# A change to a kernel

A Trainium2 kernel in raw Bass. Each change is traced through the code before it is run; then its result is given, and at the end why.

## The inputs

From the reference program:

~~~python
kernel_name = 'mk_flamingo_gated_d1_seqx_r8_8b3bd0'
~~~

The reference program's inputs, by name, type and shape:

~~~text
x: float32 [2, 256, 256]
ctx_512: float32 [2, 512, 64]
g_xattn: float32 [1]
g_ffn: float32 [1]
L0_xattn_Wq: float32 [256, 256]
L0_xattn_Wkv_expand: float32 [512, 64]
L0_xattn_Wout: float32 [256, 256]
L0_ffn_router_weight: float32 [64, 256]
L0_ffn_gate_up_proj: float32 [64, 256, 192]
L0_ffn_down_proj: float32 [64, 96, 256]
~~~

## The kernel

This version passes the check below. Parts that the changes do not touch are left out, as marked.

~~~python
from contextlib import ExitStack
import concourse.bass as bass
from concourse import mybir
ALU = mybir.AluOpType
ACT = mybir.ActivationFunctionType
AX = mybir.AxisListType
F32 = mybir.dt.float32
BF16 = mybir.dt.bfloat16
F32R = mybir.dt.float32r
U32 = mybir.dt.uint32
P = 128
B, S, H = 2, 256, 256
NH, HD, L = 16, 16, 64
E, I, TOPK, CAP = 64, 96, 8, 128
TILES = B * S // P
QT = S // P
KC = H // P
VW = HD + 1
HP = 32
HEADS = B * NH
EPS = 1e-5
BIG = 1e30
WORK = 4352
FAR = 16384
NO_TOKEN = 1024
IDS = 5
XE_RING = Y_RING = 4
UNROLL = 4
LOOKAHEAD = 8
EARLY = 40
CHUNK = 4
SCORES = 4
ROWS = TILES * TOPK
ADDS_FROM = EARLY + 4
TWO_ADDS_FROM = 56
# ... lines 36 to 39 left out
        self.static = isinstance(self.i, int)
    def plus(self, d):
        return Expert(self.i, self.slot + d)
    def from_(self, first):
        return not self.static or self.e >= first
    def exists(self):
        return not self.static or 0 <= self.e < E
def pipeline(eng, step):
    for s in range(-LOOKAHEAD, UNROLL):
        step(Expert(0, s), False)
    with eng.Fori(1, EARLY // UNROLL) as i:
        for u in range(UNROLL):
            step(Expert(i, u), False)
    for s in range(EARLY, EARLY + 2 * UNROLL):
        step(Expert(0, s), True)
    with eng.Fori(EARLY // UNROLL + 2, (E - LOOKAHEAD) // UNROLL) as i:
        for u in range(UNROLL):
            step(Expert(i, u), True)
    for s in range(E - LOOKAHEAD, E + 3):
        step(Expert(0, s), True)
def flamingo_moe(nc, x, ctx_kv, g_xattn, g_ffn, wq, wkv, wout, router, gate_up, down, out):
    with ExitStack() as stack:
        def sb(name, shape, dt=F32):
            return stack.enter_context(nc.sbuf_tensor(name, shape, dt))
        def sem(name):
            return stack.enter_context(nc.semaphore(name))
        bank = [stack.enter_context(nc.psum_tensor(f"bank{i}", [P, 512], F32)) for i in range(8)]
        xn2_dram = nc.dram_tensor("xn2_dram", (TILES * P, H), F32, kind="Internal").ap()
        ye_dram = nc.dram_tensor("ye_dram", (EARLY * CAP, H), F32, kind="Internal").ap()
        gate_w = sb("gate_w", [P, E, KC * 2 * I])
        down_w = sb("down_w", [I, E, H])
        x_sb = sb("x_sb", [P, TILES, H])
        xn = sb("xn", [P, TILES, H])
        ident = sb("ident", [P, P])
# ... lines 74 to 76 left out
        ones = sb("ones", [P, P], BF16)
        tokens = sb("tokens", [P, TILES * P])
        ids = sb("ids", [P, TILES, E, IDS], BF16)
        gates = sb("gates", [P, 2])
        tgates = sb("tgates", [P, 2])
        eps = sb("eps", [P, 1])
        stats = sb("stats", [P, TILES, 6])
        mv = sb("mv", [P, TILES, 2])
# ... lines 85 to 93 left out
        router_sb = sb("router_sb", [E, H])
        rT = sb("rT", [P, KC, E])
        expert_far = sb("expert_far", [P, EARLY])
        xe = sb("xe", [P, XE_RING, H])
# ... lines 98 to 100 left out
        work = sb("work", [P, WORK])
        def carver(tensor, words):
            used = [0]
            def take(n, dt=F32, parts=P):
                a = tensor[0:parts, used[0]:used[0] + n]
                used[0] += n
                assert used[0] <= words
                return a if dt == F32 else a.bitcast(dt)
            return take
        late = gate_w[:, EARLY:E, :].rearrange("p e n -> p (e n)")
        LATE = (E - EARLY) * KC * 2 * I
        take = carver(late, LATE)
        qT = take(4 * B * S).rearrange("p (g t) -> p g t", g=4)
        kT = take(4 * B * S).rearrange("p (g t) -> p g t", g=4)
        v_sb = take(TILES * NH * HP).rearrange("p (t h w) -> p t h w", t=TILES, w=HP)
        after_qkv = late[:, 4 * B * S * 2 + TILES * NH * HP:LATE]
        take = carver(after_qkv, 3072)
        xnT = take(KC * B * S).rearrange("p (k t) -> p k t", k=KC)
        wqT = take(KC * NH * HP).rearrange("p (k h d) -> p k h d", k=KC, d=HP)
        wkT = take(NH * HP, parts=L).rearrange("p (h d) -> p h d", d=HP)
        ctxT = take(B * S, parts=L)
        take = carver(after_qkv, 3072)
        score = [take(3 * P) for _ in range(SCORES)]
        probT = [take(3 * P) for _ in range(2)]
        take = carver(work, WORK)
        wq_sb = take(KC * H).rearrange("p (o i) -> p o i", o=KC)
        wkv_sb = take(4 * L).rearrange("p (r l) -> p r l", r=4)
        ctx_sb = take(TILES * L).rearrange("p (t l) -> p t l", t=TILES)
        wvT = take(H, parts=L)
        wout_sb = take(KC * H).rearrange("p (o i) -> p o i", o=KC)
        wout_pad = take(KC * NH * HP).rearrange("p (o h d) -> p o h d", o=KC, d=HP)
        woT = take(4 * H).rearrange("p (g n) -> p g n", g=4)
        take = carver(work, WORK)
        attT = take(4 * S).rearrange("p (g t) -> p g t", g=4)
        xn2T = [take(KC * P).rearrange("p (k t) -> p k t", k=KC) for _ in range(2)]
        take = carver(work, WORK)
# ... lines 137 to 152 left out
        C_EXPERTS = -(-ROWS * H // (KC * 2 * I))
        c_sb = gate_w[:, 0:C_EXPERTS, :].rearrange("p e n -> p (e n)")[:, 0:ROWS * H].rearrange(
            "p (r n) -> p r n", r=ROWS)
        x_in, wq_in, ctx_in, wkv_in, wout_in, router_in, gates_in = (
            sem(n) for n in ("x_in", "wq_in", "ctx_in", "wkv_in", "wout_in", "router_in", "gates_in"))
        gate_w_in, gate_w_late_in, down_w_in = sem("gate_w_in"), sem("gate_w_late_in"), sem("down_w_in")
        consts = sem("consts")
        turned = sem("turned")
        wqT_done, wkvT_done, ctxT_done, woT_done, rT_done = (
            sem(n) for n in ("wqT_done", "wkvT_done", "ctxT_done", "woT_done", "rT_done"))
        wout_padded = sem("wout_padded")
        xn_done, xnT_done = sem("xn_done"), sem("xnT_done")
        std_done, var_done = sem("std_done"), sem("var_done")
        k_mm, k_done, v_mm, v_done, q_mm, q_done = (
            sem(n) for n in ("k_mm", "k_done", "v_mm", "v_done", "q_mm", "q_done"))
        scored, masked, exped, probs_turned = (sem(n) for n in ("scored", "masked", "exped", "probs_turned"))
        inverted, scaled = sem("inverted"), sem("scaled")
        probT_act, probT_dve, pv_done = (sem(n) for n in ("probT_act", "probT_dve", "pv_done"))
# ... lines 171 to 184 left out
        c_cleared = sem("c_cleared")
        c_in = [sem(f"c_in{i}") for i in range(TILES)]
        added, out_done, stored = sem("added"), sem("out_done"), sem("stored")
        dve_step, act_step = sem("dve_step"), sem("act_step")
        n_consts = [0]
        x_tiles = x.rearrange("b (t p) h -> p (b t) h", p=P)
        out_tiles = out.rearrange("b (t p) h -> p (b t) h", p=P)
        block = stack.enter_context(nc.Block())
        @block.sync
        def _(sp):
            sp.dma_start(x_sb[:], x_tiles).then_inc(x_in, 16)
            sp.dma_start(wkv_sb, wkv.rearrange("(r p) l -> p r l", p=P)).then_inc(wkv_in, 16)
            for b in range(B):
                sp.dma_start(ctx_sb[:, QT * b:QT * b + QT, :],
                             ctx_kv[b, 0:S, :].rearrange("(t p) l -> p t l", p=P)).then_inc(ctx_in, 16)
            sp.dma_start(wq_sb, wq.rearrange("(o p) i -> p o i", p=P)).then_inc(wq_in, 16)
            sp.dma_start(gates[:, 0:1], g_xattn.partition_broadcast(P)).then_inc(gates_in, 16)
            sp.dma_start(gates[:, 1:2], g_ffn.partition_broadcast(P)).then_inc(gates_in, 16)
            sp.dma_start(wout_sb[:], wout.rearrange("(o p) i -> p o i", p=P)).then_inc(wout_in, 16)
            sp.dma_start(router_sb[:], router).then_inc(router_in, 16)
            def load_gate(e, signal):
                sp.dma_start(gate_w[:, e:e + CHUNK, :],
                             gate_up[e:e + CHUNK].rearrange("e (p c) f -> p e (c f)", c=KC)).then_inc(signal, 16)
            for e in range(0, E, CHUNK):
                if e < EARLY:
                    load_gate(e, gate_w_in)
                sp.dma_start(down_w[:, e:e + CHUNK, :],
                             down[e:e + CHUNK].rearrange("e i h -> i e h")).then_inc(down_w_in, 16)
            sp.wait_ge(pv_done, HEADS)
            for t in range(TILES):
                sp.wait_ge(xn2_done, t + 1)
                sp.dma_start(xn2_dram[t * P:t * P + P, :], xn[:, t, :]).then_inc(xn2_stored, 16)
            for e in range(EARLY, E, CHUNK):
                load_gate(e, gate_w_late_in)
            with sp.Fori(0, EARLY // UNROLL) as i:
                for u in range(UNROLL):
                    e = Expert(i, u)
                    sp.wait_ge(y_done, e.e + 1)
                    sp.dma_start(ye_dram.rearrange("(e s) h -> s e h", s=CAP)[:, bass.ds(e.e, 1), :]
                                 .rearrange("s a h -> s (a h)"), y_sb[u]).then_inc(y_out[u], 16)
            for t in range(TILES):
                sp.wait_ge(out_done, t + 1)
                sp.dma_start(out_tiles[:, t, :], xn[:, t, :]).then_inc(stored, 16)
            sp.wait_ge(stored, 16 * TILES)
        @block.gpsimd
        def _(pool):
            def const(ins):
                n_consts[0] += 1
                ins.then_inc(consts, 1)
            const(pool.memset(ident[:], 0.0))
            pool.wait_ge(consts, 1)
            const(pool.affine_select(out=ident[:], in_=ident[:], compare_op=ALU.not_equal, fill=1.0, base=0,
                                     pattern=[[-1, P]], channel_multiplier=1))
            const(pool.memset(wqT[:, :, :, HD:HP], 0.0))
            const(pool.memset(wkT[:, :, HD:HP], 0.0))
            const(pool.memset(v_sb[:, :, :, HD:HP], 0.0))
            const(pool.memset(wout_pad[:, :, :, HD:HP], 0.0))
            const(pool.memset(eps[:], EPS))
            const(pool.memset(mask[:], 0.0))
            pool.wait_ge(consts, n_consts[0])
            for c in (0, 2):
                const(pool.affine_select(out=mask[:, c * P:c * P + P], in_=mask[:, c * P:c * P + P],
                                         compare_op=ALU.is_ge, fill=BIG, base=0, pattern=[[-1, P]],
                                         channel_multiplier=1))
            pool.wait_ge(wout_in, 16)
            for o in range(KC):
                pool.tensor_copy(wout_pad[:, o, :, 0:HD],
                                 wout_sb[:, o, :].rearrange("p (h d) -> p h d", d=HD)).then_inc(wout_padded, 1)
            const(pool.memset(ones[:], 1.0))
            pool.wait_ge(consts, n_consts[0])
            const(pool.affine_select(out=earlier[:], in_=ones[:], compare_op=ALU.is_gt, fill=0.0, base=0,
                                     pattern=[[1, P]], channel_multiplier=-1))
            def count_up(out, pattern, base, per_partition):
                const(pool.iota(out, pattern=pattern, base=base, channel_multiplier=per_partition,
                                allow_small_or_imprecise_dtypes=True))
            count_up(slot1[:], [[1, P]], 1, 0)
            count_up(ids[:, :, :, 0], [[0, TILES], [0, E]], 0, 1)
            count_up(ids[:, :, :, 1], [[P, TILES], [0, E]], -NO_TOKEN, 0)
            count_up(tokens[:], [[1, TILES * P]], 0, 0)
            count_up(expert_far[:], [[-CAP, EARLY]], FAR, 0)
            const(pool.memset(xe[:], 0.0))
            pool.wait_ge(consts, n_consts[0])
            for n in range(HEADS):
                pool.wait_ge(inverted, n + 1)
                for qt, cols in enumerate((slice(0, P), slice(P, 3 * P))):
                    part = score[n % SCORES][:, cols]
                    pool.tensor_scalar(part, part, rrec[:, n, qt:qt + 1], 1.0, ALU.mult, ALU.mult).then_inc(scaled, 1)
            pool.wait_ge(xn2_stored, 16 * TILES)
            last_token, last_row = pool.to_reg(TILES * P - 1), pool.to_reg(EARLY * CAP - 1)
            def gather_tokens(e):
                pool.wait_ge(slots_done, e + 1)
                if e >= XE_RING:
                    pool.wait_ge(xe_turned, e - XE_RING + 1)
                pool.indirect_dma_start(
                    out=xe[:, e % XE_RING, :], out_offset=None, in_=xn2_dram,
                    in_offset=bass.IndirectOffsetOnAxis(ap=slot_token[:, e:e + 1], axis=0),
                    bounds_check=last_token, oob_is_err=False).then_inc(xe_in[e % XE_RING], 16)
            def gather_rows(c):
                if c == 0:
# ... lines 284 to 310 left out
        def _(pe):
            def turn_blocks(pairs, signal):
                for src, d in pairs:
                    k, m = src.shape
                    last = nc.tensor.transpose(d, src, ident[0:k, 0:k])
                last.then_inc(signal, 1)
            pe.wait_ge(consts, 2)
            pe.wait_ge(wkv_in, 16)
            turn_blocks([(wkv_sb[:, r, :], bank[1][0:L, r * P:r * P + P]) for r in range(4)], turned)
            pe.wait_ge(ctx_in, 32)
            turn_blocks([(ctx_sb[:, t, :], bank[2][0:L, t * P:t * P + P]) for t in range(TILES)], turned)
            pe.wait_ge(wq_in, 16)
            turn_blocks([(wq_sb[:, o, k * P:k * P + P], bank[0][:, (k * KC + o) * P:(k * KC + o + 1) * P])
                               for k in range(KC) for o in range(KC)], turned)
            pe.wait_ge(wkvT_done, 2)
            pe.wait_ge(ctxT_done, 1)
            pe.wait_ge(consts, n_consts[0])
            for g in range(4):
                nc.tensor.matmul(bank[4 + g][:], wkT[:, 4 * g:4 * g + 4, :].rearrange("p h d -> p (h d)"), ctxT,
                                 start=True, stop=True).then_inc(k_mm, 1)
            pe.wait_ge(xn_done, TILES)
            for k in range(KC):
                if k == 0:
                    pe.wait_ge(ctxT_done, 1)
                turn_blocks([(xn[:, t, k * P:k * P + P], bank[2 + k][:, t * P:t * P + P])
                                   for t in range(TILES)], turned)
            pe.wait_ge(wqT_done, 1)
            for t in range(TILES):
                last = nc.tensor.matmul(bank[t // 2][:, (t % 2) * H:(t % 2) * H + H], ctxT[:, t * P:t * P + P], wvT,
                                        start=True, stop=True)
                if t % 2:
                    last.then_inc(v_mm, 1)
            pe.wait_ge(xnT_done, KC)
            for g in range(4):
                pe.wait_ge(k_done, g + 1)
                for k in range(KC):
                    last = nc.tensor.matmul(bank[4 + g][:],
                                            wqT[:, k, 4 * g:4 * g + 4, :].rearrange("p h d -> p (h d)"),
                                            xnT[:, k, :], start=(k == 0), stop=(k == KC - 1))
                last.then_inc(q_mm, 1)
            pe.wait_ge(wout_padded, KC)
            pe.wait_ge(v_done, 2)
            for o in range(KC):
                turn_blocks([(wout_pad[:, o, 4 * g:4 * g + 4, :].rearrange("p h d -> p (h d)"),
                              bank[o][:, g * P:g * P + P]) for g in range(4)], turned)
            pe.wait_ge(router_in, 16)
            turn_blocks([(router_sb[:, k * P:k * P + P], bank[2][:, k * E:k * E + E]) for k in range(KC)], turned)
            pe.wait_ge(woT_done, KC)
            pe.wait_ge(rT_done, 1)
            pe.wait_ge(q_done, 4)
            def scores(n):
                b, h = n // NH, n % NH
                g, j = h // 4, h % 4
                rows = slice(HP * j, HP * j + HD)
                if n >= 4:
                    pe.wait_ge(masked, 2 * (n - 3))
                nc.tensor.matmul(bank[j][:, 0:P], qT[rows, g, b * S:b * S + P], kT[rows, g, b * S:b * S + P],
                                 start=True, stop=True)
                nc.tensor.matmul(bank[j][:, P:3 * P], qT[rows, g, b * S + P:b * S + S], kT[rows, g, b * S:b * S + S],
                                 start=True, stop=True).then_inc(scored, 1)
            def turn_probs(n):
                pe.wait_ge(scaled, 2 * n + 2)
                if n >= 2:
                    pe.wait_ge(probT_act if n % 2 == 0 else probT_dve, (n - 2) // 2 + 1)
                for c in range(3):
                    last = nc.tensor.transpose(bank[4 + n % 2][:, c * P:c * P + P],
                                               score[n % SCORES][:, c * P:c * P + P], ident[:])
                last.then_inc(probs_turned, 1)
            def turn_of(group):
                return group + (group > QT * 2)
# ... lines 381 to 397 left out
            def project(b):
                pe.wait_ge(attT_done, 4 * (b + 1))
                for qt in range(QT):
                    for g in range(4):
                        last = nc.tensor.matmul(bank[7][:, qt * H:qt * H + H], attT[:, g, qt * P:qt * P + P],
                                                woT[:, g, :], start=(g == 0), stop=(g == 3))
                last.then_inc(projected, 1)
# ... lines 405 to 411 left out
                if i - 4 == NH + 1:
                    project(0)
            project(1)
            pe.wait_ge(masked, 2 * HEADS)
            for t in range(TILES):
                pe.wait_ge(xn2_done, t + 1)
                turn_blocks([(xn[:, t, k * P:k * P + P], bank[t][:, k * P:k * P + P]) for k in range(KC)],
# ... lines 419 to 428 left out
                    last = nc.tensor.matmul(bank[7][:, t * E:t * E + E], earlier[:] if q == t else ones[:],
                                            rselb[:, q, :], start=(q == 0), stop=(q == t))
            last.then_inc(counted, 1)
            pe.wait_ge(gate_w_in, 16 * (EARLY // CHUNK))
            pe.wait_ge(down_w_in, 16 * (E // CHUNK))
            def step(s, late_part):
                if s.static and s.e == EARLY:
                    pe.wait_ge(gate_w_late_in, 16 * ((E - EARLY) // CHUNK))
                a = s.plus(LOOKAHEAD - 1)
                if a.exists():
                    pe.wait_ge(onehot_done, a.e + 1)
# ... lines 440 to 480 left out
                if a.exists():
# ... lines 482 to 486 left out
                    w = down_w[:, bass.ds(a.e, 1), :].rearrange("p a n -> p (a n)")
                    nc.tensor.matmul(bank[2][:, 0:H], hT[a.slot % 2], w, start=True, stop=True).then_inc(y_mm, 1)
                a = s.plus(-1)
                if a.exists():
                    pe.wait_ge(hid_done, a.e + 1)
                    if a.from_(1):
                        pe.wait_ge(hT_done, a.e)
                    nc.tensor.transpose(bank[5][0:I, 0:P], hid[a.slot % 2], ident[:]).then_inc(hid_turned, 1)
            pipeline(pe, step)
        @block.scalar
        def _(act):
            copy = nc.scalar.copy
            act.wait_ge(turned, 2)
            copy(ctxT, bank[2][0:L, :]).then_inc(ctxT_done, 1)
            act.wait_ge(consts, n_consts[0])
            act.wait_ge(var_done, 1)
            nc.scalar.activation(std[:], mv[:, :, 1], ACT.Sqrt, bias=eps[:]).then_inc(std_done, 1)
            for g in range(4):
                if g % 2:
                    act.wait_ge(k_mm, g + 1)
                    copy(kT[:, g, :], bank[4 + g][:]).then_inc(act_step, 1)
                    act.wait_ge(act_step, g // 2 + 1)
                    act.wait_ge(k_done, g)
                    nc.scalar.sem_inc(k_done, 1)
            act.wait_ge(turned, 5)
            copy(xnT[:, 1, :], bank[3][:]).then_inc(xnT_done, 1)
            act.wait_ge(v_mm, 2)
            for t in (2, 3):
                last = copy(v_sb[:, t, :, 0:HD], bank[1][:, (t % 2) * H:(t % 2) * H + H]
                            .rearrange("p (h d) -> p h d", d=HD))
            last.then_inc(v_done, 1)
            for g in (1, 3):
                act.wait_ge(q_mm, g + 1)
                copy(qT[:, g, :], bank[4 + g][:]).then_inc(q_done, 1)
            for o in range(KC):
                act.wait_ge(turned, 6 + o)
                copy(woT[:, :, o * P:o * P + P], bank[o][:].rearrange("p (g n) -> p g n", g=4)).then_inc(woT_done, 1)
            act.wait_ge(turned, 6 + KC)
            copy(rT[:].rearrange("p k n -> p (k n)"), bank[2][:, 0:KC * E]).then_inc(rT_done, 1)
            act.wait_ge(gates_in, 32)
            nc.scalar.activation(tgates[:], gates[:], ACT.Tanh).then_inc(tanh_done, 1)
            for i in range(HEADS + 5):
                if i < HEADS:
                    for qt in range(QT):
                        act.wait_ge(masked, 2 * i + qt + 1)
                        part = score[i % SCORES][:, 0:P] if qt == 0 else score[i % SCORES][:, P:3 * P]
                        nc.scalar.activation(part, part, ACT.Exp, bias=rmin[:, i, qt:qt + 1], scale=-1.0,
# ... lines 534 to 556 left out
            def step(s, late_part):
                a = s
                if a.exists():
                    act.wait_ge(gu_mm, a.e + 1)
                    if a.from_(2):
                        act.wait_ge(hid_done, a.e - 1)
                    nc.scalar.activation(sil[a.slot % 2], bank[3 + a.slot % 2][:, 0:I], ACT.Silu).then_inc(silu_done, 1)
                a = s.plus(-2)
                if a.exists():
                    act.wait_ge(y_mm, a.e + 1)
                    w = slot_weight[:, bass.ds(a.e, 1)]
                    if late_part and a.from_(EARLY):
                        if a.from_(EARLY + 1):
                            act.wait_ge(scattered, a.e - EARLY)
                        nc.scalar.activation(y_high[:], bank[2][:, 0:H], ACT.Copy, scale=w).then_inc(y_high_done, 1)
                    else:
                        if a.from_(Y_RING):
                            act.wait_ge(y_out[a.slot], a.i * 16)
                        nc.scalar.activation(y_sb[a.slot], bank[2][:, 0:H], ACT.Copy, scale=w).then_inc(y_done, 1)
                a = s.plus(-1)
                if a.exists():
                    act.wait_ge(hid_turned, a.e + 1)
                    if a.from_(2):
                        act.wait_ge(y_mm, a.e - 1)
                    copy(hT[a.slot % 2], bank[5][0:I, 0:P]).then_inc(hT_done, 1)
            pipeline(act, step)
        @block.vector
        def _(dve):
            v = nc.vector
            steps = [0]
            def then(ins):
                steps[0] += 1
                ins.then_inc(dve_step, 1)
                dve.wait_ge(dve_step, steps[0])
            dve.wait_ge(consts, n_consts[0])
            dve.wait_ge(x_in, 16)
            for t in range(TILES):
                then(v.bn_stats(stats[:, t, :], x_sb[:, t, :]))
            for t in range(TILES):
                last = v.bn_aggr(mv[:, t, :], stats[:, t, :])
            last.then_inc(var_done, 1)
            dve.wait_ge(turned, 1)
            v.tensor_copy(wkT[:, :, 0:HD], bank[1][0:L, 0:H].rearrange("p (h d) -> p h d", d=HD)).then_inc(wkvT_done, 1)
            v.tensor_copy(wvT, bank[1][0:L, H:2 * H]).then_inc(wkvT_done, 1)
            dve.wait_ge(std_done, 1)
            then(v.reciprocal(rstd[:], std[:]))
            for t in range(TILES):
                v.tensor_scalar(xn[:, t, :], x_sb[:, t, :], mv[:, t, 0:1], rstd[:, t:t + 1],
                                ALU.subtract, ALU.mult).then_inc(xn_done, 1)
            dve.wait_ge(turned, 3)
            for k in range(KC):
                last = v.tensor_scalar(wqT[:, k, :, 0:HD],
                                       bank[0][:, k * H:k * H + H].rearrange("p (h d) -> p h d", d=HD),
                                       -float(HD) ** -0.5, None, ALU.mult)
                if k == 0:
                    then(last)
            last.then_inc(wqT_done, 1)
            for g in range(4):
                if g % 2 == 0:
                    dve.wait_ge(k_mm, g + 1)
                    if g:
                        dve.wait_ge(k_done, g)
                    v.tensor_copy(kT[:, g, :], bank[4 + g][:]).then_inc(k_done, 1)
            dve.wait_ge(turned, 4)
            v.tensor_copy(xnT[:, 0, :], bank[2][:]).then_inc(xnT_done, 1)
            dve.wait_ge(v_mm, 1)
            for t in (0, 1):
                last = v.tensor_copy(v_sb[:, t, :, 0:HD], bank[0][:, (t % 2) * H:(t % 2) * H + H]
                                     .rearrange("p (h d) -> p h d", d=HD))
                if t == 0:
                    then(last)
            last.then_inc(v_done, 1)
            for g in (0, 2):
                dve.wait_ge(q_mm, g + 1)
                v.tensor_copy(qT[:, g, :], bank[4 + g][:]).then_inc(q_done, 1)
            def mask_scores(n):
                dve.wait_ge(scored, n + 1)
                if n >= SCORES:
                    dve.wait_ge(probs_turned, n - SCORES + 1)
                for qt, cols in enumerate((slice(0, P), slice(P, 3 * P))):
                    v.tensor_tensor_reduce(score[n % SCORES][:, cols], bank[n % 4][:, cols], mask[:, cols], 1.0, BIG,
                                           ALU.add, ALU.min, rmin[:, n, qt:qt + 1]).then_inc(masked, 1)
# ... lines 639 to 653 left out
                if b == B - 1:
                    last.then_inc(var_done, 1)
            dve.wait_ge(tanh_done, 1)
            for i in range(HEADS + 3):
                if i < HEADS:
                    mask_scores(i)
                n = i - 1
# ... lines 661 to 664 left out
                if 0 <= n < HEADS and n % 2 == 1:
                    dve.wait_ge(probs_turned, n + 1)
                    if n >= 2:
                        dve.wait_ge(pv_done, n - 1)
                    v.tensor_copy(probT[1], bank[5][:, 0:3 * P]).then_inc(probT_dve, 1)
                if i == NH + 6:
# ... lines 671 to 677 left out
            def over_experts(a):
                return a.unsqueeze(2).broadcast_to([P, TILES, E])
# ... lines 680 to 724 left out
            def step(s, late_part):
                a = s.plus(LOOKAHEAD)
                if a.exists():
                    if a.from_(2):
                        dve.wait_ge(slots_mm, a.e - 1)
                    for t in range(TILES):
                        last = v.tensor_scalar(onehot[a.slot % 2][:, t, :], slot1[:],
                                               place1[:].rearrange("p t e -> p (t e)")[:, bass.ds(a.e + t * E, 1)],
                                               None, ALU.is_equal)
                    last.then_inc(onehot_done, 1)
                a = s.plus(LOOKAHEAD - 1)
                if a.exists():
                    dve.wait_ge(slots_mm, a.e + 1)
                    v.tensor_scalar(slot_token[:, bass.ds(a.e, 1)], bank[0][:, 0:1], float(NO_TOKEN),
                                    bank[0][:, 1:2], ALU.add, ALU.add)
                    v.tensor_reduce(slot_weight[:, bass.ds(a.e, 1)], bank[0][:, 2:IDS], AX.X,
                                    ALU.add).then_inc(slots_done, 1)
                if s.static and s.e == -2:
                    find_rows()
                a = s.plus(1)
                if a.exists():
                    dve.wait_ge(xe_turned, a.e + 1)
                    if a.from_(2):
                        dve.wait_ge(gu_mm, a.e - 1)
                    v.tensor_copy(xeT[a.slot % 2].rearrange("p k t -> p (k t)"),
                                  bank[1][:, 0:KC * P]).then_inc(xeT_done, 1)
                a = s
                if a.exists():
                    dve.wait_ge(silu_done, a.e + 1)
                    if a.from_(2):
                        dve.wait_ge(hid_turned, a.e - 1)
                    v.tensor_tensor(hid[a.slot % 2], sil[a.slot % 2], bank[3 + a.slot % 2][:, I:2 * I],
                                    ALU.mult).then_inc(hid_done, 1)
                a = s.plus(-2)
                if late_part and a.exists() and a.from_(EARLY):
                    if a.from_(EARLY + 1):
                        dve.wait_ge(scattered, a.e - EARLY)
                    v.tensor_scalar(scatter[:], tokens[:], slot_token[:, bass.ds(a.e, 1)], None,
                                    ALU.is_equal).then_inc(scatter_done, 1)
                    dve.wait_ge(y_high_done, a.e - (EARLY - 1))
                    v.scalar_tensor_tensor(out=y_low[:], in0=bank[2][:, 0:H], scalar=slot_weight[:, bass.ds(a.e, 1)],
                                           in1=y_high[:].bitcast(F32), op0=ALU.mult,
                                           op1=ALU.subtract).then_inc(y_low_done, 1)
                if s.static and s.e < ADDS_FROM:
                    return
                if late_part:
                    if s.static and s.e >= TWO_ADDS_FROM:
                        c = TWO_ADDS_FROM - ADDS_FROM + 2 * (s.e - TWO_ADDS_FROM)
                        for n in (c, c + 1):
                            if n < ROWS:
                                add_rows(Expert(0, n))
                    else:
                        add_rows(s.plus(-ADDS_FROM))
# ... lines 778 to 783 left out
_INS = ['x', 'ctx_512', 'g_xattn', 'g_ffn', 'L0_xattn_Wq', 'L0_xattn_Wkv_expand', 'L0_xattn_Wout',
        'L0_ffn_router_weight', 'L0_ffn_gate_up_proj', 'L0_ffn_down_proj']
_OUTS = [((B, S, H), 'float32')]
def kernel(**inputs):
# ... lines 788 to 793 left out
    for name in _INS:
        a = _np.ascontiguousarray(inputs[name])
        arrays[f"in_{name}_dram"] = a
        args.append(nc.dram_tensor(f"in_{name}_dram", a.shape, _mybir.dt.from_np(a.dtype), kind="ExternalInput").ap())
    for i, (shape, dtype) in enumerate(_OUTS):
        dt = _mybir.dt.from_np(_np.dtype(dtype))
        args.append(nc.dram_tensor(f"out_{i}_dram", shape, dt, kind="ExternalOutput").ap())
# ... lines 801 to 805 left out
~~~

## The check

Each version is built for the chip and then run in the instruction-level simulator with its race detector on. The run must end, and the outputs must be finite and agree with the reference within bounds. A version can fail by a data race, a semaphore race, a deadlock, NaN or inf, wrong values, a read of memory that it has not written, or a refusal by the build. The simulator fills memory that was never written with NaN and refuses most reads of bytes that still belong to an earlier tile. The race detector takes semaphore waits and drains, with what follows from them, as order. Queue order serves between TensorE's matmuls and transposes, except in the row-tile case below; on another engine it does not order a compute instruction's write after an earlier compute instruction's read, whatever the distance. It also counts as data races, when nothing orders them, two engines on one PSUM bank and 32-partition quadrant, reads included; two matmuls from different row tiles of one tiling mode into one bank and quadrant; and two Pool instructions in which different Q7 cores both read or both write the same 16 partitions, the cores being counted from each operand's start partition. A wait on an engine's compute instruction covers its earlier compute instructions. Most reads of SBUF or PSUM bytes last written under another tensor's name are refused, padding included.

## Change 1, to the kernel above

~~~diff
--- before.py
+++ after.py
@@ -15,8 +15,9 @@
 TILES = B * S // P
 QT = S // P
 KC = H // P
-VW = HD + 1
 HP = 32
+GROUPS = NH * HD // P
+RESERVED = 32
 HEADS = B * NH
 EPS = 1e-5
 BIG = 1e30
@@ -44,10 +45,14 @@
         return not self.static or self.e >= first
     def exists(self):
         return not self.static or 0 <= self.e < E
-def pipeline(eng, step):
+def pipeline(eng, step, before_reserved=lambda: None):
     for s in range(-LOOKAHEAD, UNROLL):
         step(Expert(0, s), False)
-    with eng.Fori(1, EARLY // UNROLL) as i:
+    with eng.Fori(1, RESERVED // UNROLL) as i:
+        for u in range(UNROLL):
+            step(Expert(i, u), False)
+    before_reserved()
+    with eng.Fori(RESERVED // UNROLL, EARLY // UNROLL) as i:
         for u in range(UNROLL):
             step(Expert(i, u), False)
     for s in range(EARLY, EARLY + 2 * UNROLL):
@@ -78,6 +83,7 @@
         tokens = sb("tokens", [P, TILES * P])
         ids = sb("ids", [P, TILES, E, IDS], BF16)
         gates = sb("gates", [P, 2])
+        head_rows = sb("head_rows", [P, P // HD])
         tgates = sb("tgates", [P, 2])
         eps = sb("eps", [P, 1])
         stats = sb("stats", [P, TILES, 6])
@@ -107,29 +113,36 @@
                 assert used[0] <= words
                 return a if dt == F32 else a.bitcast(dt)
             return take
-        late = gate_w[:, EARLY:E, :].rearrange("p e n -> p (e n)")
-        LATE = (E - EARLY) * KC * 2 * I
-        take = carver(late, LATE)
-        qT = take(4 * B * S).rearrange("p (g t) -> p g t", g=4)
-        kT = take(4 * B * S).rearrange("p (g t) -> p g t", g=4)
+        def carver(tensor, words):
+            used = [0]
+            def take(n, dt=F32, parts=P):
+                a = tensor[0:parts, used[0]:used[0] + n]
+                used[0] += n
+                assert used[0] <= words
+                return a if dt == F32 else a.bitcast(dt)
+            return take
+        take = carver(gate_w[:, RESERVED:E, :].rearrange("p e n -> p (e n)"), (E - RESERVED) * KC * 2 * I)
+        qT = take(GROUPS * B * S).rearrange("p (g t) -> p g t", g=GROUPS)
+        kT = take(NH * B * S).rearrange("p (h t) -> p h t", h=NH)
         v_sb = take(TILES * NH * HP).rearrange("p (t h w) -> p t h w", t=TILES, w=HP)
-        after_qkv = late[:, 4 * B * S * 2 + TILES * NH * HP:LATE]
-        take = carver(after_qkv, 3072)
         xnT = take(KC * B * S).rearrange("p (k t) -> p k t", k=KC)
-        wqT = take(KC * NH * HP).rearrange("p (k h d) -> p k h d", k=KC, d=HP)
-        wkT = take(NH * HP, parts=L).rearrange("p (h d) -> p h d", d=HP)
+        take = carver(xe[:].rearrange("p r n -> p (r n)"), XE_RING * H)
+        wqT = take(KC * H).rearrange("p (k n) -> p k n", k=KC)
         ctxT = take(B * S, parts=L)
-        take = carver(after_qkv, 3072)
-        score = [take(3 * P) for _ in range(SCORES)]
-        probT = [take(3 * P) for _ in range(2)]
         take = carver(work, WORK)
         wq_sb = take(KC * H).rearrange("p (o i) -> p o i", o=KC)
         wkv_sb = take(4 * L).rearrange("p (r l) -> p r l", r=4)
         ctx_sb = take(TILES * L).rearrange("p (t l) -> p t l", t=TILES)
-        wvT = take(H, parts=L)
         wout_sb = take(KC * H).rearrange("p (o i) -> p o i", o=KC)
         wout_pad = take(KC * NH * HP).rearrange("p (o h d) -> p o h d", o=KC, d=HP)
+        wkT = take(H, parts=L)
+        wvT = take(H, parts=L)
+        take(H)
         woT = take(4 * H).rearrange("p (g n) -> p g n", g=4)
+        take = carver(work, WORK)
+        take(4 * S)
+        score = [take(3 * P) for _ in range(SCORES)]
+        probT = [take(3 * P) for _ in range(2)]
         take = carver(work, WORK)
         attT = take(4 * S).rearrange("p (g t) -> p g t", g=4)
         xn2T = [take(KC * P).rearrange("p (k t) -> p k t", k=KC) for _ in range(2)]
@@ -156,15 +169,15 @@
         x_in, wq_in, ctx_in, wkv_in, wout_in, router_in, gates_in = (
             sem(n) for n in ("x_in", "wq_in", "ctx_in", "wkv_in", "wout_in", "router_in", "gates_in"))
         gate_w_in, gate_w_late_in, down_w_in = sem("gate_w_in"), sem("gate_w_late_in"), sem("down_w_in")
-        consts = sem("consts")
+        ident_built, eps_built, v_padded, consts = sem("ident_built"), sem("eps_built"), sem("v_padded"), sem("consts")
+        heads_built, k_act, k_dve, xe_cleared = sem("heads_built"), sem("k_act"), sem("k_dve"), sem("xe_cleared")
         turned = sem("turned")
         wqT_done, wkvT_done, ctxT_done, woT_done, rT_done = (
             sem(n) for n in ("wqT_done", "wkvT_done", "ctxT_done", "woT_done", "rT_done"))
         wout_padded = sem("wout_padded")
         xn_done, xnT_done = sem("xn_done"), sem("xnT_done")
         std_done, var_done = sem("std_done"), sem("var_done")
-        k_mm, k_done, v_mm, v_done, q_mm, q_done = (
-            sem(n) for n in ("k_mm", "k_done", "v_mm", "v_done", "q_mm", "q_done"))
+        k_mm, v_mm, v_done, q_mm, q_done = sem("k_mm"), sem("v_mm"), sem("v_done"), sem("q_mm"), sem("q_done")
         scored, masked, exped, probs_turned = (sem(n) for n in ("scored", "masked", "exped", "probs_turned"))
         inverted, scaled = sem("inverted"), sem("scaled")
         probT_act, probT_dve, pv_done = (sem(n) for n in ("probT_act", "probT_dve", "pv_done"))
@@ -185,7 +198,7 @@
         c_cleared = sem("c_cleared")
         c_in = [sem(f"c_in{i}") for i in range(TILES)]
         added, out_done, stored = sem("added"), sem("out_done"), sem("stored")
-        dve_step, act_step = sem("dve_step"), sem("act_step")
+        dve_step = sem("dve_step")
         n_consts = [0]
         x_tiles = x.rearrange("b (t p) h -> p (b t) h", p=P)
         out_tiles = out.rearrange("b (t p) h -> p (b t) h", p=P)
@@ -206,7 +219,7 @@
                 sp.dma_start(gate_w[:, e:e + CHUNK, :],
                              gate_up[e:e + CHUNK].rearrange("e (p c) f -> p e (c f)", c=KC)).then_inc(signal, 16)
             for e in range(0, E, CHUNK):
-                if e < EARLY:
+                if e < RESERVED:
                     load_gate(e, gate_w_in)
                 sp.dma_start(down_w[:, e:e + CHUNK, :],
                              down[e:e + CHUNK].rearrange("e i h -> i e h")).then_inc(down_w_in, 16)
@@ -214,7 +227,7 @@
             for t in range(TILES):
                 sp.wait_ge(xn2_done, t + 1)
                 sp.dma_start(xn2_dram[t * P:t * P + P, :], xn[:, t, :]).then_inc(xn2_stored, 16)
-            for e in range(EARLY, E, CHUNK):
+            for e in range(RESERVED, E, CHUNK):
                 load_gate(e, gate_w_late_in)
             with sp.Fori(0, EARLY // UNROLL) as i:
                 for u in range(UNROLL):
@@ -231,27 +244,31 @@
             def const(ins):
                 n_consts[0] += 1
                 ins.then_inc(consts, 1)
-            const(pool.memset(ident[:], 0.0))
-            pool.wait_ge(consts, 1)
-            const(pool.affine_select(out=ident[:], in_=ident[:], compare_op=ALU.not_equal, fill=1.0, base=0,
-                                     pattern=[[-1, P]], channel_multiplier=1))
-            const(pool.memset(wqT[:, :, :, HD:HP], 0.0))
-            const(pool.memset(wkT[:, :, HD:HP], 0.0))
-            const(pool.memset(v_sb[:, :, :, HD:HP], 0.0))
+            pool.memset(ident[:], 0.0).then_inc(ident_built, 1)
+            pool.wait_ge(ident_built, 1)
+            pool.affine_select(out=ident[:], in_=ident[:], compare_op=ALU.not_equal, fill=1.0, base=0,
+                               pattern=[[-1, P]], channel_multiplier=1).then_inc(ident_built, 1)
+            pool.memset(head_rows[:], 1.0).then_inc(heads_built, 1)
+            pool.wait_ge(heads_built, 1)
+            pool.affine_select(out=head_rows[:], in_=head_rows[:], compare_op=ALU.is_ge, fill=0.0, base=0,
+                               pattern=[[-HD, P // HD]], channel_multiplier=1).then_inc(heads_built, 1)
+            pool.wait_ge(heads_built, 2)
+            pool.affine_select(out=head_rows[:], in_=head_rows[:], compare_op=ALU.is_ge, fill=0.0, base=HD - 1,
+                               pattern=[[HD, P // HD]], channel_multiplier=-1).then_inc(heads_built, 1)
+            pool.memset(eps[:], EPS).then_inc(eps_built, 1)
+            pool.memset(v_sb[:, :, :, HD:HP], 0.0).then_inc(v_padded, 1)
             const(pool.memset(wout_pad[:, :, :, HD:HP], 0.0))
-            const(pool.memset(eps[:], EPS))
+            pool.wait_ge(wout_in, 16)
+            for o in range(KC):
+                pool.tensor_copy(wout_pad[:, o, :, 0:HD],
+                                 wout_sb[:, o, :].rearrange("p (h d) -> p h d", d=HD)).then_inc(wout_padded, 1)
             const(pool.memset(mask[:], 0.0))
+            const(pool.memset(ones[:], 1.0))
             pool.wait_ge(consts, n_consts[0])
             for c in (0, 2):
                 const(pool.affine_select(out=mask[:, c * P:c * P + P], in_=mask[:, c * P:c * P + P],
                                          compare_op=ALU.is_ge, fill=BIG, base=0, pattern=[[-1, P]],
                                          channel_multiplier=1))
-            pool.wait_ge(wout_in, 16)
-            for o in range(KC):
-                pool.tensor_copy(wout_pad[:, o, :, 0:HD],
-                                 wout_sb[:, o, :].rearrange("p (h d) -> p h d", d=HD)).then_inc(wout_padded, 1)
-            const(pool.memset(ones[:], 1.0))
-            pool.wait_ge(consts, n_consts[0])
             const(pool.affine_select(out=earlier[:], in_=ones[:], compare_op=ALU.is_gt, fill=0.0, base=0,
                                      pattern=[[1, P]], channel_multiplier=-1))
             def count_up(out, pattern, base, per_partition):
@@ -262,13 +279,14 @@
             count_up(ids[:, :, :, 1], [[P, TILES], [0, E]], -NO_TOKEN, 0)
             count_up(tokens[:], [[1, TILES * P]], 0, 0)
             count_up(expert_far[:], [[-CAP, EARLY]], FAR, 0)
-            const(pool.memset(xe[:], 0.0))
-            pool.wait_ge(consts, n_consts[0])
             for n in range(HEADS):
                 pool.wait_ge(inverted, n + 1)
                 for qt, cols in enumerate((slice(0, P), slice(P, 3 * P))):
                     part = score[n % SCORES][:, cols]
                     pool.tensor_scalar(part, part, rrec[:, n, qt:qt + 1], 1.0, ALU.mult, ALU.mult).then_inc(scaled, 1)
+            pool.wait_ge(pv_done, HEADS)
+            pool.memset(xe[:], 0.0).then_inc(xe_cleared, 1)
+            pool.wait_ge(xe_cleared, 1)
             pool.wait_ge(xn2_stored, 16 * TILES)
             last_token, last_row = pool.to_reg(TILES * P - 1), pool.to_reg(EARLY * CAP - 1)
             def gather_tokens(e):
@@ -314,59 +332,55 @@
                     k, m = src.shape
                     last = nc.tensor.transpose(d, src, ident[0:k, 0:k])
                 last.then_inc(signal, 1)
-            pe.wait_ge(consts, 2)
+            pe.wait_ge(ident_built, 2)
             pe.wait_ge(wkv_in, 16)
             turn_blocks([(wkv_sb[:, r, :], bank[1][0:L, r * P:r * P + P]) for r in range(4)], turned)
             pe.wait_ge(ctx_in, 32)
             turn_blocks([(ctx_sb[:, t, :], bank[2][0:L, t * P:t * P + P]) for t in range(TILES)], turned)
             pe.wait_ge(wq_in, 16)
             turn_blocks([(wq_sb[:, o, k * P:k * P + P], bank[0][:, (k * KC + o) * P:(k * KC + o + 1) * P])
-                               for k in range(KC) for o in range(KC)], turned)
+                         for k in range(KC) for o in range(KC)], turned)
             pe.wait_ge(wkvT_done, 2)
             pe.wait_ge(ctxT_done, 1)
-            pe.wait_ge(consts, n_consts[0])
-            for g in range(4):
-                nc.tensor.matmul(bank[4 + g][:], wkT[:, 4 * g:4 * g + 4, :].rearrange("p h d -> p (h d)"), ctxT,
-                                 start=True, stop=True).then_inc(k_mm, 1)
-            pe.wait_ge(xn_done, TILES)
-            for k in range(KC):
-                if k == 0:
-                    pe.wait_ge(ctxT_done, 1)
-                turn_blocks([(xn[:, t, k * P:k * P + P], bank[2 + k][:, t * P:t * P + P])
-                                   for t in range(TILES)], turned)
+            for g in range(GROUPS):
+                nc.tensor.matmul(bank[4 + g][:], wkT[:, g * P:g * P + P], ctxT, start=True, stop=True).then_inc(k_mm, 1)
+            pe.wait_ge(router_in, 16)
+            turn_blocks([(router_sb[:, k * P:k * P + P], bank[3][:, k * E:k * E + E]) for k in range(KC)], turned)
             pe.wait_ge(wqT_done, 1)
             for t in range(TILES):
                 last = nc.tensor.matmul(bank[t // 2][:, (t % 2) * H:(t % 2) * H + H], ctxT[:, t * P:t * P + P], wvT,
                                         start=True, stop=True)
                 if t % 2:
                     last.then_inc(v_mm, 1)
-            pe.wait_ge(xnT_done, KC)
-            for g in range(4):
-                pe.wait_ge(k_done, g + 1)
-                for k in range(KC):
-                    last = nc.tensor.matmul(bank[4 + g][:],
-                                            wqT[:, k, 4 * g:4 * g + 4, :].rearrange("p h d -> p (h d)"),
-                                            xnT[:, k, :], start=(k == 0), stop=(k == KC - 1))
-                last.then_inc(q_mm, 1)
+            pe.wait_ge(xn_done, TILES)
+            pe.wait_ge(rT_done, 1)
+            for k in range(KC):
+                turn_blocks([(xn[:, t, k * P:k * P + P], bank[2 + k][:, t * P:t * P + P])
+                             for t in range(TILES)], turned)
             pe.wait_ge(wout_padded, KC)
             pe.wait_ge(v_done, 2)
             for o in range(KC):
                 turn_blocks([(wout_pad[:, o, 4 * g:4 * g + 4, :].rearrange("p h d -> p (h d)"),
                               bank[o][:, g * P:g * P + P]) for g in range(4)], turned)
-            pe.wait_ge(router_in, 16)
-            turn_blocks([(router_sb[:, k * P:k * P + P], bank[2][:, k * E:k * E + E]) for k in range(KC)], turned)
+            pe.wait_ge(xnT_done, KC)
+            for g in range(GROUPS):
+                for k in range(KC):
+                    last = nc.tensor.matmul(bank[6 + g][:], wqT[:, k, g * P:g * P + P], xnT[:, k, :],
+                                            start=(k == 0), stop=(k == KC - 1))
+                last.then_inc(q_mm, 1)
             pe.wait_ge(woT_done, KC)
-            pe.wait_ge(rT_done, 1)
-            pe.wait_ge(q_done, 4)
+            pe.wait_ge(k_act, NH // 2)
+            pe.wait_ge(k_dve, NH // 2)
+            pe.wait_ge(q_done, GROUPS)
+            pe.wait_ge(v_padded, 1)
             def scores(n):
                 b, h = n // NH, n % NH
-                g, j = h // 4, h % 4
-                rows = slice(HP * j, HP * j + HD)
+                g, j = h // (NH // GROUPS), n % 4
                 if n >= 4:
                     pe.wait_ge(masked, 2 * (n - 3))
-                nc.tensor.matmul(bank[j][:, 0:P], qT[rows, g, b * S:b * S + P], kT[rows, g, b * S:b * S + P],
+                nc.tensor.matmul(bank[j][:, 0:P], qT[:, g, b * S:b * S + P], kT[:, h, b * S:b * S + P],
                                  start=True, stop=True)
-                nc.tensor.matmul(bank[j][:, P:3 * P], qT[rows, g, b * S + P:b * S + S], kT[rows, g, b * S:b * S + S],
+                nc.tensor.matmul(bank[j][:, P:3 * P], qT[:, g, b * S + P:b * S + S], kT[:, h, b * S:b * S + S],
                                  start=True, stop=True).then_inc(scored, 1)
             def turn_probs(n):
                 pe.wait_ge(scaled, 2 * n + 2)
@@ -412,6 +426,7 @@
                 if i - 4 == NH + 1:
                     project(0)
             project(1)
+            pe.wait_ge(consts, n_consts[0])
             pe.wait_ge(masked, 2 * HEADS)
             for t in range(TILES):
                 pe.wait_ge(xn2_done, t + 1)
@@ -429,11 +444,9 @@
                     last = nc.tensor.matmul(bank[7][:, t * E:t * E + E], earlier[:] if q == t else ones[:],
                                             rselb[:, q, :], start=(q == 0), stop=(q == t))
             last.then_inc(counted, 1)
-            pe.wait_ge(gate_w_in, 16 * (EARLY // CHUNK))
+            pe.wait_ge(gate_w_in, 16 * (RESERVED // CHUNK))
             pe.wait_ge(down_w_in, 16 * (E // CHUNK))
             def step(s, late_part):
-                if s.static and s.e == EARLY:
-                    pe.wait_ge(gate_w_late_in, 16 * ((E - EARLY) // CHUNK))
                 a = s.plus(LOOKAHEAD - 1)
                 if a.exists():
                     pe.wait_ge(onehot_done, a.e + 1)
@@ -492,37 +505,32 @@
                     if a.from_(1):
                         pe.wait_ge(hT_done, a.e)
                     nc.tensor.transpose(bank[5][0:I, 0:P], hid[a.slot % 2], ident[:]).then_inc(hid_turned, 1)
-            pipeline(pe, step)
+            pipeline(pe, step, lambda: pe.wait_ge(gate_w_late_in, 16 * ((E - RESERVED) // CHUNK)))
         @block.scalar
         def _(act):
             copy = nc.scalar.copy
             act.wait_ge(turned, 2)
             copy(ctxT, bank[2][0:L, :]).then_inc(ctxT_done, 1)
-            act.wait_ge(consts, n_consts[0])
+            act.wait_ge(eps_built, 1)
             act.wait_ge(var_done, 1)
             nc.scalar.activation(std[:], mv[:, :, 1], ACT.Sqrt, bias=eps[:]).then_inc(std_done, 1)
-            for g in range(4):
-                if g % 2:
-                    act.wait_ge(k_mm, g + 1)
-                    copy(kT[:, g, :], bank[4 + g][:]).then_inc(act_step, 1)
-                    act.wait_ge(act_step, g // 2 + 1)
-                    act.wait_ge(k_done, g)
-                    nc.scalar.sem_inc(k_done, 1)
-            act.wait_ge(turned, 5)
+            act.wait_ge(heads_built, 3)
+            act.wait_ge(k_mm, 2)
+            for h in range(NH // 2, NH):
+                nc.scalar.activation(kT[:, h, :], bank[5][:], ACT.Copy,
+                                     scale=head_rows[:, h % (P // HD):h % (P // HD) + 1]).then_inc(k_act, 1)
+            act.wait_ge(turned, 4)
+            copy(rT[:].rearrange("p k n -> p (k n)"), bank[3][:, 0:KC * E]).then_inc(rT_done, 1)
+            act.wait_ge(v_mm, 2)
+            copy(v_sb[:, QT:2 * QT, :, 0:HD],
+                 bank[1][:].rearrange("p (t h d) -> p t h d", t=QT, d=HD)).then_inc(v_done, 1)
+            act.wait_ge(turned, 6)
             copy(xnT[:, 1, :], bank[3][:]).then_inc(xnT_done, 1)
-            act.wait_ge(v_mm, 2)
-            for t in (2, 3):
-                last = copy(v_sb[:, t, :, 0:HD], bank[1][:, (t % 2) * H:(t % 2) * H + H]
-                            .rearrange("p (h d) -> p h d", d=HD))
-            last.then_inc(v_done, 1)
-            for g in (1, 3):
-                act.wait_ge(q_mm, g + 1)
-                copy(qT[:, g, :], bank[4 + g][:]).then_inc(q_done, 1)
             for o in range(KC):
-                act.wait_ge(turned, 6 + o)
+                act.wait_ge(turned, 7 + o)
                 copy(woT[:, :, o * P:o * P + P], bank[o][:].rearrange("p (g n) -> p g n", g=4)).then_inc(woT_done, 1)
-            act.wait_ge(turned, 6 + KC)
-            copy(rT[:].rearrange("p k n -> p (k n)"), bank[2][:, 0:KC * E]).then_inc(rT_done, 1)
+            act.wait_ge(q_mm, 2)
+            copy(qT[:, 1, :], bank[7][:]).then_inc(q_done, 1)
             act.wait_ge(gates_in, 32)
             nc.scalar.activation(tgates[:], gates[:], ACT.Tanh).then_inc(tanh_done, 1)
             for i in range(HEADS + 5):
@@ -588,7 +596,6 @@
                 steps[0] += 1
                 ins.then_inc(dve_step, 1)
                 dve.wait_ge(dve_step, steps[0])
-            dve.wait_ge(consts, n_consts[0])
             dve.wait_ge(x_in, 16)
             for t in range(TILES):
                 then(v.bn_stats(stats[:, t, :], x_sb[:, t, :]))
@@ -596,7 +603,7 @@
                 last = v.bn_aggr(mv[:, t, :], stats[:, t, :])
             last.then_inc(var_done, 1)
             dve.wait_ge(turned, 1)
-            v.tensor_copy(wkT[:, :, 0:HD], bank[1][0:L, 0:H].rearrange("p (h d) -> p h d", d=HD)).then_inc(wkvT_done, 1)
+            v.tensor_copy(wkT, bank[1][0:L, 0:H]).then_inc(wkvT_done, 1)
             v.tensor_copy(wvT, bank[1][0:L, H:2 * H]).then_inc(wkvT_done, 1)
             dve.wait_ge(std_done, 1)
             then(v.reciprocal(rstd[:], std[:]))
@@ -604,31 +611,19 @@
                 v.tensor_scalar(xn[:, t, :], x_sb[:, t, :], mv[:, t, 0:1], rstd[:, t:t + 1],
                                 ALU.subtract, ALU.mult).then_inc(xn_done, 1)
             dve.wait_ge(turned, 3)
-            for k in range(KC):
-                last = v.tensor_scalar(wqT[:, k, :, 0:HD],
-                                       bank[0][:, k * H:k * H + H].rearrange("p (h d) -> p h d", d=HD),
-                                       -float(HD) ** -0.5, None, ALU.mult)
-                if k == 0:
-                    then(last)
-            last.then_inc(wqT_done, 1)
-            for g in range(4):
-                if g % 2 == 0:
-                    dve.wait_ge(k_mm, g + 1)
-                    if g:
-                        dve.wait_ge(k_done, g)
-                    v.tensor_copy(kT[:, g, :], bank[4 + g][:]).then_inc(k_done, 1)
-            dve.wait_ge(turned, 4)
+            v.tensor_scalar(wqT.rearrange("p k n -> p (k n)"), bank[0][:], -float(HD) ** -0.5, None,
+                            ALU.mult).then_inc(wqT_done, 1)
+            dve.wait_ge(heads_built, 3)
+            dve.wait_ge(k_mm, 1)
+            for h in range(NH // 2):
+                v.tensor_scalar(kT[:, h, :], bank[4][:], head_rows[:, h:h + 1], None, ALU.mult).then_inc(k_dve, 1)
+            dve.wait_ge(v_mm, 1)
+            v.tensor_copy(v_sb[:, 0:QT, :, 0:HD],
+                          bank[0][:].rearrange("p (t h d) -> p t h d", t=QT, d=HD)).then_inc(v_done, 1)
+            dve.wait_ge(turned, 5)
             v.tensor_copy(xnT[:, 0, :], bank[2][:]).then_inc(xnT_done, 1)
-            dve.wait_ge(v_mm, 1)
-            for t in (0, 1):
-                last = v.tensor_copy(v_sb[:, t, :, 0:HD], bank[0][:, (t % 2) * H:(t % 2) * H + H]
-                                     .rearrange("p (h d) -> p h d", d=HD))
-                if t == 0:
-                    then(last)
-            last.then_inc(v_done, 1)
-            for g in (0, 2):
-                dve.wait_ge(q_mm, g + 1)
-                v.tensor_copy(qT[:, g, :], bank[4 + g][:]).then_inc(q_done, 1)
+            dve.wait_ge(q_mm, 1)
+            v.tensor_copy(qT[:, 0, :], bank[6][:]).then_inc(q_done, 1)
             def mask_scores(n):
                 dve.wait_ge(scored, n + 1)
                 if n >= SCORES:
@@ -654,6 +649,7 @@
                 if b == B - 1:
                     last.then_inc(var_done, 1)
             dve.wait_ge(tanh_done, 1)
+            dve.wait_ge(consts, n_consts[0])
             for i in range(HEADS + 3):
                 if i < HEADS:
                     mask_scores(i)
~~~

### Trace

1. Hunks in order.
 - Constants: `VW` is removed; `GROUPS` = 16*16/128 = 2 and `RESERVED` = 32 are added.
 - `pipeline`: the loop is split at 32, with a hook between the halves.
 - `head_rows` [128, 8] is added.
 - Carving: qT, kT, v_sb and xnT go in gate_w experts 32..63. wqT and ctxT go in xe. wkT, wvT, score and probT go in work, and woT moves.
 - Semaphores: `consts` is partly split into ident_built, heads_built, eps_built, v_padded and xe_cleared. k_done becomes k_act/k_dve, and act_step is dropped.
 - SP: the early/late gate split is at 32.
 - Pool: constants are reordered, and the xe memset follows `pv_done`.
 - PE: K has 2 groups, the router turn moves to bank 3, Q goes to banks 6/7, and scores contract over 128 rows.
 - ACT and DVE: masked K copies, renumbered `turned` waits, single V copies, and a later `consts` wait on DVE.

2. Do the carvings fit?
 - Late gate_w: 32*384 = 12288 words. qT 1024 + kT 8192 + v_sb 2048 + xnT 1024 = 12288, an exact fit.
 - xe: 512 + 512 = 1024 of 1024.
 - work: 512+256+256+512+1024 = 2560, wkT and wvT to 3072, the gap to 3328, woT to 4352 = WORK.
 - Second view: the gap to 1024, score to 2560, probT to 3328, so woT is untouched.
 - The new tensor adds 32 bytes per partition. All asserts hold.

3. Loop split. `Fori(1, 8)` gives s = 4..31, the hook runs, then `Fori(8, 10)` gives 32..39 and the static part starts at 40. No step is lost or doubled, and `late_part` stays False through 39. The PE hook waits for 16*8 = 128 on gate_w_late_in, and `range(32, 64, 4)` issues 8 loads. The early wait is 128 for 8 loads. Could the gate matmul for expert 32 run at step 31? That matmul is left out. The old wait stood at the start of step 40 for expert 40, and the new one stands at the same distance before expert 32. SP issues the late loads before its first `y_done` wait, so they do not depend on expert results.

4. Late loads over live data. SP waits `pv_done` HEADS first. The PE score and Q matmuls that read qT, kT and xnT precede the last PV in PE order. PE's waits on k_act, k_dve, q_done, xnT_done, v_done and v_padded order the writers. `c_sb` takes experts 0..21 (ROWS*H = 8192 words, 22 experts), clear of 32 and above.

5. Pool constants.
 - ident: memset, wait 1, select to 2; PE waits 2.
 - head_rows: the three instructions are separated by waits 1 and 2; both readers wait 3.
 - First select: p - 16j >= 0 keeps 1. Second: 15 + 16j - p >= 0 keeps it. So column j is 1 exactly on rows 16j..16j+15.
 - consts: wout_pad, mask and ones make 3, and the wait follows them before mask and ones are read.
 - `wout_padded` also covers the earlier pad memset. All increments of each semaphore come from Pool in order.

6. `turned` counts: wkv 1, ctx 2, wq 3, router 4, xn 5 and 6, wout 7 and 8.
 - DVE waits 1, 3, 5 for banks 1, 0, 2.
 - ACT waits 2, 4, 6, 7, 8 for banks 2, 3, 3, 0, 1.
 - The total stays 8, so later uses of the signal would keep their base.

7. PSUM reuse.
 - V into bank 0 follows `wqT_done`; V into bank 1 follows `wkvT_done` 2.
 - xn into bank 2 follows `ctxT_done`, and into bank 3 follows `rT_done`.
 - wout into banks 0/1 follows `v_done` 2, one increment from each reader.
 - Scores in banks 0..3 follow woT_done 2 and xnT_done 2.
 - Turned probabilities in banks 4/5 follow k_act 8 and k_dve 8. Banks 6/7 are released by q_done 2.
 - DVE reads bank 4 at k_mm 1 while PE writes bank 5. DVE reads bank 0 at v_mm 1 while PE writes bank 1. DVE reads bank 2 at turned 5 while PE writes bank 3. ACT reads bank 0 at turned 7 while PE writes bank 1. These are distinct banks throughout.

8. Is there a cycle? PE needs wqT from DVE. DVE needs std from ACT, which needs eps, var_done and `turned` 2 only, and PE issues `turned` 2 before waiting on wkvT_done. ACT then needs heads_built and k_mm 2, which PE issues before waiting on wqT_done. `rT_done` needs ACT past its eight K copies and turned 4, both already fed. `v_done` 2 needs v_mm only. PE's wait on `wout_padded` meets Pool, which by then waits only on `wout_in`. No cycle results. Pool's later `pv_done` wait follows its last scaled head, so PE can finish PV.

9. Values. wkT column 16h+d puts head h at row 16(h%8)+d of group h//8. K is multiplied by `head_rows` column h%8 (ACT uses modulo for 8..15, DVE uses h for 0..7). qT group g = h//8 has the same row order, because bank 0 holds k*256 + o*128 + column. The 128-row contraction therefore adds only exact zeros from other heads; bank contents are finite. Bank j = n%4 equals the `bank[n % 4]` that `mask_scores` reads. The wait `masked >= 2*(n-3)` at n = 4 is 2 and at n = 31 is 56, each the previous user of that bank.

10. Operand legality. DVE `tensor_scalar` takes one PSUM tensor and a [P,1] SBUF scalar. ACT Copy with a [P,1] scale is the form already used for y. The PSUM operands are fp32. Pool touches SBUF only. The V copies move 2*16*16 = 512 elements on both sides.

11. score now lies over wout_sb and wout_pad. DVE first writes score[0] after `scored` 1, a PE matmul issued after the wout_pad transposes; PE had waited `wout_padded` 2, which ends Pool's reads of wout_sb. probT over wkT/wvT is written after probs_turned, later than the K and V matmuls. xn2T at 1024..1535 overlaps score[0] and score[1]. Its source transposes follow every turn_probs on PE, and those waited for `scaled` 64, so that closes where the copies wait for the turn.

12. xe. The memset waits `pv_done` HEADS, after PE's last use of wqT and ctxT, and Pool waits `xe_cleared` before the first gather. The ring bytes are initialised under xe's own name.

13. Moved consts waits. DVE waits for the full count before mask_scores, the first reader of mask. slot1, tokens, ids and expert_far come later. PE waits it before `earlier` and `ones`. ACT directly needs only eps and head_rows, and later work is behind `masked`. Hidden parts of residual, values and the fourth work carving could use moved bytes or `VW`/`act_step`; the printed lines do not show it.

14. Weighing. No printed line yields a race, cycle, wrong row or space failure. The riskiest new access is the score write over wout_pad in work, closed by `pe.wait_ge(wout_padded, KC)` followed by `.then_inc(scored, 1)`. Next is the xe reuse, closed by `pool.wait_ge(pv_done, HEADS)`. The remaining doubt is in the left-out carving lines. The forecast is a pass.

Verdict before the run: it passes the check (chance of passing: 83 in 100).

### Result

The version passed the check.

## Why change 1 passed

A near version deadlocked:

~~~text
DeadlockException: Deadlock detected!
simulate(): machine quiescent with 65 timeline(s) still parked — deadlock:
  core 0 I-186: parked on SemWait { wait: SyncWait { sync_type: semaphore, id: 137, ant_name: Some("inverted"), wait_mode: sem_ge_imm, wait_value: Some(1), wait_reg: None }, receive_overhead_ns: 35 }
  core 0 I-2607: parked on SemWait { wait: SyncWait { sync_type: semaphore, id: 134, ant_name: Some("masked"), wait_mode: sem_ge_imm, wait_value: Some(1), wait_reg: None }, receive_overhead_ns: 8 }
[cut]
~~~

From that version to this one:

~~~diff
--- before.py
+++ after.py
@@ -171,5 +171,5 @@
         gate_w_in, gate_w_late_in, down_w_in = sem("gate_w_in"), sem("gate_w_late_in"), sem("down_w_in")
         ident_built, eps_built, v_padded, consts = sem("ident_built"), sem("eps_built"), sem("v_padded"), sem("consts")
-        heads_built, k_act, k_dve = sem("heads_built"), sem("k_act"), sem("k_dve")
+        heads_built, k_act, k_dve, xe_cleared = sem("heads_built"), sem("k_act"), sem("k_dve"), sem("xe_cleared")
         turned = sem("turned")
         wqT_done, wkvT_done, ctxT_done, woT_done, rT_done = (
@@ -286,6 +286,6 @@
                     pool.tensor_scalar(part, part, rrec[:, n, qt:qt + 1], 1.0, ALU.mult, ALU.mult).then_inc(scaled, 1)
             pool.wait_ge(pv_done, HEADS)
-            const(pool.memset(xe[:], 0.0))
-            pool.wait_ge(consts, n_consts[0])
+            pool.memset(xe[:], 0.0).then_inc(xe_cleared, 1)
+            pool.wait_ge(xe_cleared, 1)
             pool.wait_ge(xn2_stored, 16 * TILES)
             last_token, last_row = pool.to_reg(TILES * P - 1), pool.to_reg(EARLY * CAP - 1)
~~~

The riskiest move is the clear of `xe`. wqT and ctxT now live there, so the memset must come after PE's last reads of them, and `pool.wait_ge(pv_done, HEADS)` is enough for that. `const()` raises `n_consts[0]` while the program is built, and DVE waits for that final number before its first `mask_scores`.

The printed constants give 3 memsets, 2 mask selects, 1 `earlier` and 5 `count_up` calls, 11 in all. Pool issues each of them before its loop over heads. The separate semaphore in `pool.memset(xe[:], 0.0).then_inc(xe_cleared, 1)` keeps the clear out of that number.

The near version used `const(pool.memset(xe[:], 0.0))`, which made 12. DVE then waits for the twelfth increment, Pool waits for `inverted`, and the clear itself waits for every head's PV. The message shows `inverted` parked at 1 and `masked` parked at 1. The latter fits ACT's first Exp wait, `2 * i + qt + 1`. The DVE wait on `consts` is not in the printed part of the message. It follows from the code, and the repair, which only takes the clear out of that count, passed. The deciding rule comes from the code: a wait may not count an increment that depends on work behind that wait. The near version's cycle is in the program's own waits, and the Trainium skill's page "Debugging Trainium Hangs" lists unsatisfiable semaphore waits as a cause of hangs. Neither version was run on a chip.

The trace in hindsight. The forecast was right. Step 12 found the order that protects wqT and ctxT, and step 13 listed the moved waits. The gap lies between steps 8, 12 and 13: the final `consts` number was never counted, and no step asked whether all of its increments come before Pool's wait on `inverted`. Step 5 counted only the first 3. That count, 11 from the printed lines, is what excludes the near version's cycle. Steps 3, 11 and 13 left doubts in unprinted lines (the matmul of expert 32, the xn2T copies, residual and values); the pass settles them for the simulator only.

To carry over. When a memset that feeds a build-time semaphore count moves behind a late wait, count the final total and check every wait on it, on all engines, for work that the late wait itself needs.
